# A change to a kernel

A Trainium2 kernel in raw Bass. Each change is traced through the code before it is run; then its result is given, and at the end why.

## The inputs

From the reference program:

~~~python
kernel_name = 'mk_cond_resid_d4_seqx_r2_f6d737'
~~~

The reference program's inputs, by name, type and shape:

~~~text
x: float32 [8, 512, 512]
cond_1024: float32 [8, 512]
L0_cond_W_z: float32 [512, 512]
L0_cond_U_z: float32 [512, 512]
L0_cond_C_z: float32 [512, 512]
L0_cond_b_z: float32 [512]
L0_cond_W_r: float32 [512, 512]
L0_cond_U_r: float32 [512, 512]
L0_cond_C_r: float32 [512, 512]
L0_cond_b_r: float32 [512]
L0_cond_W: float32 [512, 512]
L0_cond_U: float32 [512, 512]
L0_cond_C: float32 [512, 512]
L0_cond_b: float32 [512]
L1_cond_conv_b: float32 [512]
L1_cond_Wp: float32 [512, 128]
L1_cond_bp: float32 [128]
L1_cond_Ws: float32 [512, 64]
L1_cond_bs: float32 [64]
L1_cond_A_log: float32 [64]
L1_cond_dt_log: float32 [64]
L1_cond_Wo: float32 [64, 512]
L1_cond_bo: float32 [512]
L2_cond_W: float32 [512, 1024]
L2_cond_b: float32 [512]
L2_cond_alpha: float32 [512]
L3_cond_base_up: float32 [512, 512]
L3_cond_base_down: float32 [512, 512]
L3_cond_ln_gamma: float32 [512]
L3_cond_ln_beta: float32 [512]
L3_cond_W1: float32 [512, 512]
L3_cond_bias1: float32 [512]
L3_cond_W2: float32 [512, 16384]
L3_cond_bias2: float32 [16384]
~~~

## The kernel

This version passes the check below. Parts that the changes do not touch are left out, as marked.

~~~python
import concourse.bass as bass
from concourse import mybir
from contextlib import ExitStack
B, T, E, P = 8, 512, 512, 128
KT = E // P
STEPS = 16
TOK = STEPS * B
CHUNKS = T // STEPS
TAPS = B
HIST = (TAPS - 1) * B
N1 = 64
RANK = 8
LR = RANK * B
PIECES = 4 * RANK
SLOTS = 4
PARTS = 3
GR, GZ, GH, GG = range(4)
(V_BZ, V_BR, V_B, V_CONVB, V_BO, V_L2B, V_ALPHA, V_GAMMA, V_BETA, V_BIAS1) = range(10)
V_BIAS2 = 10 * KT
V_COND = V_BIAS2 + PIECES * KT
V_ALL = V_COND + KT * B
(S_BPB, S_BPC, S_BS, S_ALOG, S_DTLOG) = range(5)
LN_EPS = 1e-5
SERIES = 7
K_L0, K_L2 = 11, 3
K_SOFT = 6 + SERIES
K_L1 = K_SOFT + 5
K_F = 2
def four_layer_kernel(nc, x_in, w_stage, w2_in, w_proj, vecs_in, cond_in, wp_in, ws_in, wo_in, small_in, out):
    fp32, bf16 = mybir.dt.float32, mybir.dt.bfloat16
    ALU, ACT, AX = mybir.AluOpType, mybir.ActivationFunctionType, mybir.AxisListType
    with ExitStack() as ctx:
        def sb(name, shape, dt=fp32):
            return ctx.enter_context(nc.sbuf_tensor(name, shape, dt))
        def bank(name):
            return ctx.enter_context(nc.psum_tensor(name, [P, 512], fp32))
        def sem(name):
            return ctx.enter_context(nc.semaphore(name))
        U = sb("U", [P, 4, PARTS, KT, E], bf16)
        PW = sb("PW", [P, 6, KT, E])
        W_R, W_Z, W_H, W_G, W_DOWN, W_UP = range(6)
        WP = sb("WP", [P, KT, 2 * N1])
        WS = sb("WS", [P, KT, N1])
        WO = sb("WO", [N1, E])
# ... lines 45 to 51 left out
        leak = sb("leak", [P, KT])
# ... lines 53 to 67 left out
        HS = sb("HS", [P, PARTS, KT, B])
        RH = sb("RH", [P, PARTS, KT, B])
        HG = sb("HG", [P, PARTS, KT, B])
        SR, SZ, SH, SG = (sb(n, [P, KT, B]) for n in ("SR", "SZ", "SH", "SG"))
        RT, ZT, HT, GT = (sb(n, [P, KT, B]) for n in ("RT", "ZT", "HT", "GT"))
        ZC, ZH, HL, GX, GP = (sb(n, [P, KT, B]) for n in ("ZC", "ZH", "HL", "GX", "GP"))
        X = sb("X", [P, 2, KT, TOK])
        X1 = sb("X1", [P, 2, KT, HIST + TOK])
        F = sb("F", [P, 4, PARTS, KT, TOK])
        CONV = sb("CONV", [P, KT, TOK])
        CM = sb("CM", [P, 2, TOK])
        X2 = sb("X2", [P, KT, TOK])
        X3 = sb("X3", [P, KT, TOK])
        MT = sb("MT", [P, KT, TOK])
        OUTB = sb("OUTB", [P, KT, TOK])
# ... lines 83 to 85 left out
        VV = sb("VV", [N1, B, STEPS])
        YS = sb("YS", [N1, B, STEPS])
        UM = sb("UM", [LR, TOK])
        VM = sb("VM", [LR, TOK])
        A = [bank("A0"), bank("A1")]
        Z, G = bank("Z"), bank("G")
        C0, C1, C2, C3 = (bank(f"C{i}") for i in range(4))
# ... lines 93 to 117 left out
        lrt_evac = sem("lrt_evac")
        pro_abs = sem("pro_abs")
        pro_sig = sem("pro_sig")
        preA_done = sem("preA_done")
        preZ_done = sem("preZ_done")
        preG_done = sem("preG_done")
        sumA_done = sem("sumA_done")
        sumZ_done = sem("sumZ_done")
        sumG_done = sem("sumG_done")
        r_ready = sem("r_ready")
        z_ready = sem("z_ready")
        hh_ready = sem("hh_ready")
        gate_ready = sem("gate_ready")
        gp_ready = sem("gp_ready")
        hg_new = sem("hg_new")
        rh_ready = sem("rh_ready")
        h_ready = sem("h_ready")
        hg_ready = sem("hg_ready")
        x1_added = sem("x1_added")
        x3_added = sem("x3_added")
        conv_mul = sem("conv_mul")
        conv_added = sem("conv_added")
        x2_init = sem("x2_init")
        chain_l0 = sem("chain_l0")
        chain_l2 = sem("chain_l2")
        chain_l1 = sem("chain_l1")
        chain_f = sem("chain_f")
        chain_fg = sem("chain_fg")
# ... lines 146 to 157 left out
        F_R = sem("F_R")
        F_Z = sem("F_Z")
        F_H = sem("F_H")
        projG_done = sem("projG_done")
        F_G = sem("F_G")
# ... lines 163 to 176 left out
            def __init__(self, base):
                self.base, self.n = base, 0
            def next(self):
                self.n += 1
                return self.base + self.n
        HSh = HS[:, :, :, :].bitcast(bf16).rearrange("p g k (b two) -> p g k b two", two=2)
        RHh = RH[:, :, :, :].bitcast(bf16).rearrange("p g k (b two) -> p g k b two", two=2)
        HGh = HG[:, :, :, :].bitcast(bf16).rearrange("p g k (b two) -> p g k b two", two=2)
        Fh = F[:, :, :, :, :].bitcast(bf16).rearrange("p a g m (n two) -> p a g m n two", two=2)
        def vec(i):
            return vecs[:, i * KT:(i + 1) * KT]
        condT = vecs[:, V_COND:V_COND + KT * B].rearrange("p (k b) -> p k b", b=B)
        HALVES = ((0, slice(0, 2)), (1, slice(2, 4)))
        def over_b(v):
            return v.unsqueeze(2).to_broadcast([P, KT, B])
        def over_tok(v, n=KT):
            return v.unsqueeze(2).to_broadcast([P, n, TOK])
        def mask_tok():
            return batchmask[:, :].unsqueeze(1).to_broadcast([LR, STEPS, B])
        def on(i, first, last):
            return not isinstance(i, int) or first <= i <= last
        def at(i, n):
            return isinstance(i, int) and i == n
        def l0_on(i): return on(i, 0, CHUNKS - 1)
        def conv_on(i): return on(i, 1, CHUNKS)
        def l2_on(i): return on(i, 2, CHUNKS + 1)
        def l3_on(i): return on(i, 3, CHUNKS + 2)
        def l0_chunks(i):
            return min(i + 1, CHUNKS) if isinstance(i, int) else i + 1
        def w2_on(i): return isinstance(i, int) and i < 2
        HEAD = 4
        LAST = CHUNKS + 2
        def wavefront(eng, iteration):
            for i in range(HEAD):
                iteration(i, i % 2)
            with eng.Fori(HEAD // 2, CHUNKS // 2) as pair:
                iteration(2 * pair, 0)
                iteration(2 * pair + 1, 1)
            for i in range(CHUNKS, LAST + 1):
                iteration(i, i % 2)
        block = ctx.enter_context(nc.Block())
        @block.sync
        def _(sp):
            for n in range(SLOTS):
                sp.dma_start(stage[:, n, :, :], w_stage[n]).then_inc(piece_in[n], 16)
            for n in range(SLOTS, 2 * SLOTS):
                if n - SLOTS < 3:
                    sp.wait_ge(cond_prod_done, n - SLOTS + 1)
                else:
                    sp.wait_ge(split_done, 1)
                sp.dma_start(stage[:, n % SLOTS, :, :], w_stage[n]).then_inc(piece_in[n % SLOTS], 16)
            def load_w2(p, slot):
                sp.dma_start(stage[:, slot, :, :].rearrange("p k n -> p (k n)"), w2_in[bass.ds(p, 1), :, :].rearrange("a p n -> p (a n)")).then_inc(piece_in[slot], 16)
            sp.dma_start(X[:, 1, :, :], x_in[1]).then_inc(x_loaded[1], 16)
            for p in range(SLOTS):
                if p < 3:
                    sp.wait_ge(split_done, p + 2)
                else:
                    sp.wait_ge(h_prod_done, 1)
                load_w2(p, p)
            with sp.Fori(1, 4) as q:
                for j in range(SLOTS):
                    sp.wait_ge(w2_done, 4 * q + j - 3)
                    load_w2(4 * q + j, j)
            sp.wait_ge(x1_added, STEPS + 1)
            sp.dma_start(X[:, 0, :, :], x_in[2]).then_inc(x_loaded[0], 16)
            with sp.Fori(4, 8) as q:
                for j in range(SLOTS):
                    sp.wait_ge(w2_done, 4 * q + j - 3)
                    load_w2(4 * q + j, j)
            def iteration(i, par):
                if on(i, 2, CHUNKS - 2):
                    sp.wait_ge(x1_added, STEPS * i + 1)
                    load_x(i + 1, 1 - par)
                if l3_on(i):
                    sp.wait_ge(out_ready, i - 2)
                    sp.dma_start(chunk_of(out, i - 3), OUTB[:, :, :].rearrange("p k n -> p (k n)")).then_inc(stored, 16)
            def chunk_of(t, c):
                if isinstance(c, int):
                    return t[c].rearrange("p k n -> p (k n)")
                return t[bass.ds(c, 1), :, :, :].rearrange("a p k n -> p (a k n)")
            def load_x(c, par):
                sp.dma_start(X[:, par, :, :].rearrange("p k n -> p (k n)"), chunk_of(x_in, c)).then_inc(x_loaded[par], 16)
            for i in range(HEAD):
                iteration(i, i % 2)
            with sp.Fori(HEAD // 2, CHUNKS // 2 - 1) as pair:
                iteration(2 * pair, 0)
                iteration(2 * pair + 1, 1)
            for i in range(CHUNKS - 2, LAST + 1):
                iteration(i, i % 2)
            sp.wait_ge(stored, 16 * CHUNKS)
        @block.gpsimd
        def _(pool):
            pool.memset(identf[:, :], 0.0).then_inc(ident_set, 1)
            pool.memset(identb[:, :], 0.0).then_inc(ident_set, 1)
            pool.wait_ge(ident_set, 2)
            for m in (identf, identb):
                pool.affine_select(out=m[:, :], in_=m[:, :], compare_op=ALU.not_equal, fill=1.0, base=0,
                                   pattern=[[-1, P]], channel_multiplier=1).then_inc(idents, 1)
            pool.memset(X1[:, 0, :, 0:HIST], 0.0).then_inc(x1_added, 1)
            pool.memset(zeros[:, :], 0.0).then_inc(x3_added, 1)
            def step(i, par, t, khalf, tap):
                step0, step2 = STEPS * i + t, STEPS * (i - 2) + t
                if l2_on(i):
                    pool.wait_ge(hg_ready, step2 + 2)
                    pool.tensor_tensor(X3[:, :, bass.ds(t * B, B)], X2[:, :, bass.ds(t * B, B)], HG[:, 0, :, :],
                                       ALU.add).then_inc(x3_added, 1)
                if l0_on(i):
                    pool.wait_ge(h_ready, 2 * step0 + 4)
                    pool.tensor_tensor(X1[:, par, :, bass.ds(t * B + HIST, B)], X[:, par, :, bass.ds(t * B, B)],
                                       HS[:, 0, :, :], ALU.add).then_inc(x1_added, 1)
                if conv_on(i):
                    ks = slice(2 * khalf, 2 * khalf + 2)
                    weight = condT[:, ks, bass.ds(tap, 1)].to_broadcast([P, 2, TOK])
                    done = STEPS * (i - 1) + t
                    pool.wait_ge(conv_added, done + i)
                    pool.tensor_tensor(CM[:, :, :], X1[:, 1 - par, ks, bass.ds(tap * B, TOK)], weight,
                                       ALU.mult).then_inc(conv_mul, 1)
                    pool.wait_ge(conv_mul, done + 1)
                    pool.tensor_tensor(CONV[:, ks, :], CONV[:, ks, :], CM[:, :, :], ALU.add).then_inc(conv_added, 1)
            def iteration(i, par):
                if on(i, 1, CHUNKS + 1):
                    pool.wait_ge(x1_added, STEPS * l0_chunks(i - 1) + 1)
                if l2_on(i):
                    pool.tensor_tensor(X2[:, :, :], X1[:, par, :, HIST:HIST + TOK], over_tok(vec(V_BO)),
                                       ALU.add).then_inc(x2_init, 1)
                if conv_on(i):
                    if on(i, 2, LAST):
                        pool.tensor_copy(X1[:, 1 - par, :, 0:HIST], X1[:, par, :, TOK:TOK + HIST]).then_inc(hist_copied, 1)
                        pool.wait_ge(hist_copied, i - 1)
                    if on(i, 2, LAST):
                        pool.wait_ge(l1_proj_done, i - 1)
                    pool.tensor_tensor(CONV[:, :, :], over_tok(vec(V_CONVB)), over_tok(zeros[:, :]),
                                       ALU.add).then_inc(conv_added, 1)
                if l0_on(i) or l2_on(i):
                    if at(i, LAST):
                        return
                    for khalf in range(2):
                        with pool.Fori(0, TAPS) as tap:
                            step(i, par, TAPS * khalf + tap, khalf, tap)
            pool.wait_ge(vecs_loaded, 16)
            pool.wait_ge(x_loaded[0], 16)
            iteration(0, 0)
            pool.wait_ge(x_loaded[1], 16)
            for i in range(1, HEAD):
                iteration(i, i % 2)
            with pool.Fori(HEAD // 2, CHUNKS // 2) as pair:
                iteration(2 * pair, 0)
                iteration(2 * pair + 1, 1)
            for i in range(CHUNKS, CHUNKS + 2):
                iteration(i, i % 2)
        @block.scalar
        def _(act):
# ... lines 330 to 336 left out
            for dst, src in ((WP, wp_in), (WS, ws_in)):
                act.dma_start(dst[:, :, :], src).then_inc(l1w_in, 16)
            act.dma_start(WO[:, :], wo_in).then_inc(l1w_in, 16)
            act.wait_ge(ln_var, 1)
            act.activation(lns[:, 0:1], lns[:, 3:4], ACT.Sqrt).then_inc(ln_root, 1)
            act.preload_act_table_set("sigmoid_and_others")
            act.wait_ge(pro_abs, 1)
            act.activation(sp2[:, 1, :], sp2[:, 0, :], ACT.Sigmoid).then_inc(pro_sig, 1)
            for n, g in enumerate((GR, GZ, GH)):
                slot = (3, 0, 1)[n]
                act.wait_ge(piece_in[slot], 16 if n == 0 else 32)
                for k in range(KT):
                    act.activation(U[:, g, 0, k, :], stage[:, slot, k, :], ACT.Copy).then_inc(hi_done, 1)
# ... lines 350 to 353 left out
            for k in range(KT):
                act.activation(U[:, GG, 0, k, :], stage[:, 2, k, :], ACT.Copy).then_inc(hi_done, 1)
            for k in range(KT):
                act.wait_ge(rem_done, KT * 3 + k + 1)
                act.activation(U[:, GG, 1, k, :], stage[:, 2, k, :], ACT.Copy).then_inc(mid_done3, 1)
            act.wait_ge(h_pre_ready, 1)
            act.activation(hT[:, :, :], hpre[:, :, :], ACT.Gelu).then_inc(ht_ready, 1)
            act.preload_act_table_set("sigmoid_and_others")
            def step(i, t):
                step0, step2 = STEPS * i + t, STEPS * (i - 2) + t
                if l2_on(i):
                    act.wait_ge(sumG_done, step2 + 1)
                    act.activation(GT[:, :, :], SG[:, :, :], ACT.Sigmoid).then_inc(gate_ready, 1)
                    act.wait_ge(gp_ready, step2 + 1)
                    act.wait_ge(x3_added, step2 + 1)
                    act.activation(HG[:, 0, :, :], GP[:, :, :], ACT.Tanh).then_inc(hg_new, 1)
                if l0_on(i):
                    for j, ks in HALVES:
                        act.wait_ge(sumA_done, 4 * step0 + 1 + j)
                        act.activation(RT[:, ks, :], SR[:, ks, :], ACT.Sigmoid).then_inc(r_ready, 1)
                    act.wait_ge(sumZ_done, step0 + 1)
                    act.activation(ZT[:, :, :], SZ[:, :, :], ACT.Sigmoid).then_inc(z_ready, 1)
                    for j, ks in HALVES:
                        act.wait_ge(sumA_done, 4 * step0 + 3 + j)
                        act.activation(HT[:, ks, :], SH[:, ks, :], ACT.Tanh).then_inc(hh_ready, 1)
            def iteration(i, par):
                if l2_on(i):
                    act.wait_ge(l1_abs, i - 1)
                    act.activation(QS[:, :], AX1[:, :], ACT.Sigmoid).then_inc(l1_sig, 1)
                    act.wait_ge(l1_c, i - 1)
                    act.activation(CT[:, :], CL[:, :], ACT.Tanh).then_inc(l1_tanh, 1)
                if l3_on(i):
                    act.wait_ge(mid_done, i - 2)
                    act.activation(MT[:, :, :].rearrange("p k n -> p (k n)"), C2[:, :], ACT.Gelu).then_inc(mid_act, 1)
                    act.preload_act_table_set("sigmoid_and_others")
                if at(i, LAST):
                    return
                with act.Fori(0, STEPS // 4) as q:
                    for j in range(4):
                        step(i, 4 * q + j)
            wavefront(act, iteration)
        @block.vector
        def _(dve):
            dve.memset(HS[:, :, 0:2, :], 0.0).then_inc(h_ready, 1)
            dve.memset(HS[:, :, 2:4, :], 0.0).then_inc(h_ready, 1)
            dve.memset(YS[:, :, :], 0.0).then_inc(lr_evac, 1)
            dve.memset(decmask[:, :, :], 1.0).then_inc(lr_evac, 1)
            pro = Count(0)
# ... lines 402 to 406 left out
            dve.wait_ge(pro_chain, pro.next())
            dve.tensor_scalar(lns[:, 1:2], lns[:, 0:1], 1.0 / E, None, ALU.mult).then_inc(pro_chain, 1)
            dve.wait_ge(pro_chain, pro.next())
            dve.tensor_scalar(cond[:, :], cond[:, :], lns[:, 1:2], None, ALU.subtract).then_inc(pro_chain, 1)
            dve.wait_ge(pro_chain, pro.next())
            dve.tensor_tensor(lnsq[:, :], cond[:, :], cond[:, :], ALU.mult).then_inc(pro_chain, 1)
# ... lines 413 to 420 left out
            dve.wait_ge(pro_chain, pro.next())
            dve.tensor_scalar(lns[:, 2:3], lns[:, 2:3], 0.5, None, ALU.mult).then_inc(pro_chain, 1)
            dve.wait_ge(pro_chain, pro.next())
            dve.reciprocal(lns[:, 0:1], lns[:, 2:3]).then_inc(pro_chain, 1)
# ... lines 425 to 471 left out
            dve.tensor_tensor(cTg[:, :, :], C2[:, 0:KT * B].rearrange("p (k b) -> p k b", b=B),
                              over_b(vec(V_GAMMA)), ALU.mult).then_inc(pro_chain, 1)
            dve.wait_ge(pro_chain, pro.next())
            dve.tensor_tensor(cT[:, :, :], cTg[:, :, :], over_b(vec(V_BETA)), ALU.add).then_inc(ct_ready, 1)
            for g, v in ((GR, V_BR), (GZ, V_BZ), (GH, V_B)):
                dve.wait_ge(cond_prod_done, g + 1)
                bankg = (C0, C1, C3)[g]
                dve.tensor_tensor(vbias[:, g, :, :], bankg[:, 0:KT * B].rearrange("p (k b) -> p k b", b=B),
                                  over_b(vec(v)), ALU.add).then_inc(vb_ready, 1)
            def split_weights(n, g, slot):
                for k in range(KT):
                    dve.wait_ge(hi_done, KT * n + k + 1)
                    dve.tensor_tensor(stage[:, slot, k, :], stage[:, slot, k, :], U[:, g, 0, k, :], ALU.subtract).then_inc(rem_done, 1)
                for k in range(KT):
                    dve.wait_ge(mid_done3, KT * n + k + 1)
                    last = dve.tensor_tensor(U[:, g, 2, k, :], stage[:, slot, k, :], U[:, g, 1, k, :], ALU.subtract)
                last.then_inc(split_done, 1)
# ... lines 489 to 493 left out
            dve.tensor_tensor(hpre[:, :, :], C2[:, 64:64 + KT * B].rearrange("p (k b) -> p k b", b=B),
                              over_b(vec(V_BIAS1)), ALU.add).then_inc(h_pre_ready, 1)
            def reduce_parts(dst, src, n):
                return dve.tensor_reduce(dst, src[:, 0:n * PARTS * B].rearrange("p (m g b) -> p m b g", g=PARTS, b=B), AX.X, ALU.add)
            def step(i, t, j4):
                step0, step2 = STEPS * i + t, STEPS * (i - 2) + t
                l0, l2 = K_L0 * step0, K_L2 * step2
                if l2_on(i):
                    dve.wait_ge(preG_done, step2 + 1)
                    reduce_parts(SG[:, :, :], G, KT).then_inc(sumG_done, 1)
                    dve.tensor_tensor(HL[:, :, :], HG[:, 0, :, :], over_b(leak[:, :]), ALU.mult).then_inc(chain_l2, 1)
                    dve.wait_ge(gate_ready, step2 + 1)
                    dve.tensor_tensor(GX[:, :, :], GT[:, :, :], X2[:, :, bass.ds(t * B, B)], ALU.mult).then_inc(chain_l2, 1)
                    dve.wait_ge(chain_l2, l2 + 2)
                    dve.tensor_tensor(GP[:, :, :], GX[:, :, :], HL[:, :, :], ALU.add).then_inc(gp_ready, 1)
                if l0_on(i):
                    for j, ks in HALVES:
                        dve.wait_ge(preA_done, 4 * step0 + 1 + j)
                        reduce_parts(SR[:, ks, :], A[j], 2).then_inc(sumA_done, 1)
                if l0_on(i):
                    for j, ks in HALVES:
                        dve.wait_ge(r_ready, 2 * step0 + 1 + j)
                        dve.tensor_tensor(RH[:, 0, ks, :], RT[:, ks, :], HS[:, 0, ks, :], ALU.mult).then_inc(chain_l0, 1)
                    for j, ks in HALVES:
                        dve.wait_ge(chain_l0, l0 + 1 + j)
                        dve.tensor_tensor(RH[:, 1, ks, :], RH[:, 0, ks, :], RHh[:, 0, ks, :, 1], ALU.subtract).then_inc(chain_l0, 1)
                    for j, ks in HALVES:
                        dve.wait_ge(chain_l0, l0 + 3 + j)
                        dve.tensor_tensor(RH[:, 2, ks, :], RH[:, 1, ks, :], RHh[:, 1, ks, :, 1], ALU.subtract).then_inc(rh_ready, 1)
                if l2_on(i):
                    dve.wait_ge(hg_new, step2 + 1)
                    dve.tensor_tensor(HG[:, 1, :, :], HG[:, 0, :, :], HGh[:, 0, :, :, 1], ALU.subtract).then_inc(chain_l2, 1)
                    dve.wait_ge(chain_l2, l2 + 3)
                    dve.tensor_tensor(HG[:, 2, :, :], HG[:, 1, :, :], HGh[:, 1, :, :, 1], ALU.subtract).then_inc(hg_ready, 1)
                if l0_on(i):
                    dve.wait_ge(preZ_done, step0 + 1)
                    reduce_parts(SZ[:, :, :], Z, KT).then_inc(sumZ_done, 1)
                    dve.wait_ge(z_ready, step0 + 1)
                    dve.scalar_tensor_tensor(ZC[:, :, :], ZT[:, :, :], 1.0, HS[:, 0, :, :], ALU.subtract, ALU.mult).then_inc(chain_l0, 1)
                    for j, ks in HALVES:
                        dve.wait_ge(preA_done, 4 * step0 + 3 + j)
                        reduce_parts(SH[:, ks, :], A[j], 2).then_inc(sumA_done, 1)
                    for j, ks in HALVES:
                        dve.wait_ge(hh_ready, 2 * step0 + 1 + j)
                        dve.tensor_tensor(ZH[:, ks, :], ZT[:, ks, :], HT[:, ks, :], ALU.mult).then_inc(chain_l0, 1)
                    dve.wait_ge(x1_added, step0 + 1)
                    for j, ks in HALVES:
                        dve.wait_ge(chain_l0, l0 + 6 + j)
                        dve.tensor_tensor(HS[:, 0, ks, :], ZH[:, ks, :], ZC[:, ks, :], ALU.subtract).then_inc(chain_l0, 1)
                    for j, ks in HALVES:
                        dve.wait_ge(chain_l0, l0 + 8 + j)
                        dve.tensor_tensor(HS[:, 1, ks, :], HS[:, 0, ks, :], HSh[:, 0, ks, :, 1], ALU.subtract).then_inc(chain_l0, 1)
                    for j, ks in HALVES:
                        dve.wait_ge(chain_l0, l0 + 10 + j)
                        dve.tensor_tensor(HS[:, 2, ks, :], HS[:, 1, ks, :], HSh[:, 1, ks, :, 1], ALU.subtract).then_inc(h_ready, 1)
                if w2_on(i):
                    piece = STEPS * i + t
                    dve.wait_ge(w2_done, piece + 1)
                    dve.tensor_tensor(lowrank[:, bass.ds(piece, 1), :, :].rearrange("p a k b -> p (a k) b"),
                                      (C0, C1)[j4 % 2][:, 0:KT * B].rearrange("p (k b) -> p k b", b=B),
                                      vecs[:, bass.ds(piece * KT + V_BIAS2, KT)].unsqueeze(2).to_broadcast([P, KT, B]),
                                      ALU.add).then_inc(lr_evac, 1)
            def split_inputs(g, psum, bias, chain, base, ready):
                dve.tensor_tensor(F[:, g, 0, :, :].rearrange("p m (t b) -> p m t b", b=B),
                                  psum[:, :].rearrange("p (m t b) -> p m t b", m=KT, b=B), bias, ALU.add).then_inc(chain, 1)
                dve.wait_ge(chain, base + 1)
                dve.tensor_tensor(F[:, g, 1, :, :], F[:, g, 0, :, :], Fh[:, g, 0, :, :, 1], ALU.subtract).then_inc(chain, 1)
                dve.wait_ge(chain, base + 2)
                dve.tensor_tensor(F[:, g, 2, :, :], F[:, g, 1, :, :], Fh[:, g, 1, :, :, 1], ALU.subtract).then_inc(ready, 1)
            def vb(g):
                return vbias[:, g, :, :].unsqueeze(2).to_broadcast([P, KT, STEPS, B])
            def iteration(i, par):
                if at(i, 2):
                    dve.wait_ge(lr_evac, PIECES + 2)
                    for n, dst in ((1, B1[:, :, :, :]), (2, A2[:, :, :, :]), (0, A1B2[:, 0, :, :, :]), (3, A1B2[:, 1, :, :, :])):
                        dve.tensor_copy(dst, lowrank[:, n * RANK:(n + 1) * RANK, :, :].rearrange("p r k b -> p k r b")).then_inc(lr_packed, 1)
                if l2_on(i):
                    dve.wait_ge(l1_proj_done, i - 1)
                    ch = Count(K_L1 * (i - 2))
                    dve.tensor_scalar(XB[:, :], C3[0:N1, 0:TOK], small[:, S_BPB:S_BPB + 1], None, ALU.add).then_inc(chain_l1, 1)
                    dve.wait_ge(chain_l1, ch.next())
                    dve.tensor_scalar(RL[:, :], XB[:, :], 0.0, None, ALU.max).then_inc(chain_l1, 1)
# ... lines 576 to 617 left out
                if l3_on(i):
# ... lines 619 to 621 left out
                    dve.scalar_tensor_tensor(OUTB[:, :, :].rearrange("p k n -> p (k n)"), X3[:, :, :].rearrange("p k n -> p (k n)"), 2.0,
                                             C2[:, :], ALU.mult, ALU.add).then_inc(out_ready, 1)
                if at(i, 2):
                    for n, dst in ((0, A1T), (1, B2T)):
                        dve.wait_ge(lrt_done, n + 1)
                        dve.tensor_copy(dst[:, :], (Z, G)[n][0:LR, :]).then_inc(lrt_evac, 1)
                if at(i, LAST):
                    return
# ... lines 630 to 632 left out
            wavefront(dve, iteration)
        @block.tensor
        def _(pe):
            def project(dst, weights, moving, start=True, stop=True):
                for m in range(KT):
                    for k in range(KT):
                        last = pe.matmul(dst(m), weights(k, m), moving(k), start=start and m == 0 and k == 0,
                                         stop=stop and k == KT - 1, skip_group_check=True)
                return last
            def tile(t, m):
                return t[:, m * P:(m + 1) * P]
            pe.wait_ge(vecs_loaded, 16)
            for g in range(3):
                pe.wait_ge(piece_in[g], 16)
                bankg = (C0, C1, C3)[g]
                project(lambda m: bankg[:, m * B:(m + 1) * B], lambda k, m: tile(stage[:, g, k, :], m),
                        lambda k: condT[:, k, :]).then_inc(cond_prod_done, 1)
            pe.wait_ge(idents, 2)
            pe.wait_ge(ln_ready, 1)
# ... lines 652 to 655 left out
            def hidden():
                pe.wait_ge(ct_ready, 1)
                pe.wait_ge(piece_in[3], 32)
                project(lambda m: C2[:, 64 + m * B:64 + (m + 1) * B], lambda k, m: tile(stage[:, 3, k, :], m),
                        lambda k: cT[:, k, :], ).then_inc(h_prod_done, 1)
            def product(g, moving, banks, done, inject_t, ready=None, values=None, prepare=None):
                for kh in range(2):
                    if kh == 1 and ready is not None:
                        pe.wait_ge(ready, values[1])
                    for psum, ms in banks:
                        for m in ms:
                            for k in (2 * kh, 2 * kh + 1):
                                for u in range(PARTS):
                                    at_col = (m - ms[0]) * PARTS * B
                                    last = pe.matmul(psum[:, at_col:at_col + PARTS * B], U[:, g, u, k, m * P:(m + 1) * P],
                                                     moving[:, :, k, :, 1], start=m == ms[0] and k == 0 and u == 0,
                                                     stop=k == KT - 1 and u == PARTS - 1, skip_group_check=True)
                        if kh == 1:
                            last.then_inc(done, 1)
                    if kh == 0:
                        for psum, ms in banks:
                            rhs = Fh[:, g, :, ms[0]:ms[-1] + 1, bass.ds(inject_t * B, B), 1].rearrange("p g m b -> p m g b")
                            pe.matmul(psum[:, 0:len(ms) * PARTS * B], identb[:, :], rhs, start=False, stop=False,
                                      skip_group_check=True)
                        if prepare is not None:
                            prepare()
            halves = ((A[0], (0, 1)), (A[1], (2, 3)))
            whole_z, whole_g = ((Z, (0, 1, 2, 3)),), ((G, (0, 1, 2, 3)),)
            def step(i, t, j4, quarter):
                step0, step2 = STEPS * i + t, STEPS * (i - 2) + t
                values = [None, None]
                def snap_values():
                    values[:] = [pe.snap(2 * step0 + 1), pe.snap(2 * step0 + 2)]
                if l2_on(i):
                    pe.wait_ge(hg_ready, step2 + 1)
                    product(GG, HGh, whole_g, preG_done, t, prepare=snap_values if l0_on(i) else None)
                elif l0_on(i):
                    snap_values()
                if l0_on(i):
                    pe.wait_ge(h_ready, values[0])
                    product(GR, HSh, halves, preA_done, t, h_ready, values)
                    product(GZ, HSh, whole_z, preZ_done, t)
                    pe.wait_ge(rh_ready, values[0])
                    product(GH, RHh, halves, preA_done, t, rh_ready, values)
                if w2_on(i):
                    piece = STEPS * i + t
                    pe.wait_ge(piece_in[j4], 16 * (4 * i + 3) + 16 * quarter)
                    pe.wait_ge(lr_evac, piece + 1)
                    project(lambda m: (C0, C1)[j4 % 2][:, m * B:(m + 1) * B], lambda k, m: tile(stage[:, j4, k, :], m),
                            lambda k: hT[:, k, :]).then_inc(w2_done, 1)
            def iteration(i, par):
                if at(i, 2):
# ... lines 708 to 713 left out
                if l2_on(i):
                    pe.wait_ge(conv_added, (STEPS + 1) * (i - 1))
                    if at(i, 2):
                        pe.wait_ge(l1w_in, 48)
# ... lines 718 to 760 left out
                if l0_on(i):
                    if at(i, 0):
                        pe.wait_ge(w_proj_in[2], 16)
                    if on(i, 2, LAST):
                        pe.wait_ge(l1_evac, i - 1)
                    project(lambda m: tile(C3, m), lambda k, m: tile(PW[:, W_H, k, :], m), lambda k: X[:, par, k, :]).then_inc(projH_done, 1)
                if l2_on(i):
                    pe.wait_ge(F_R, l0_chunks(i))
# ... lines 769 to 774 left out
                if l3_on(i):
# ... lines 776 to 780 left out
                    last.then_inc(v_done, 1)
                    if at(i, 3):
                        pe.wait_ge(w_proj_in[5], 16)
                    project(lambda m: tile(C2, m), lambda k, m: tile(PW[:, W_UP, k, :], m), lambda k: MT[:, k, :], stop=False)
                if l2_on(i):
                    if at(i, 2):
                        pe.wait_ge(w_proj_in[3], 16)
                    pe.wait_ge(x2_ready, i - 1)
                    project(lambda m: tile(C0, m), lambda k, m: tile(PW[:, W_G, k, :], m), lambda k: X2[:, k, :]).then_inc(projG_done, 1)
                if l3_on(i):
                    pe.wait_ge(v_masked, i - 2)
                    for m in range(KT):
                        if m == 0 and l0_on(i):
# ... lines 794 to 818 left out
            def x_count(i, par):
                return 8 * (i - par) + 16
            wavefront(pe, iteration)
_OUT = (CHUNKS, P, KT, TOK)
def kernel(**inputs):
# ... lines 824 to 828 left out
    def rows(w):
        return w.reshape(KT, P, -1).transpose(1, 0, 2)
    def column(v):
        return v.reshape(KT, P).T
# ... lines 833 to 849 left out
    for name, v in laid.items():
        v = _np.ascontiguousarray(v)
        arrays[name + "_dram"] = v
        args.append(nc.dram_tensor(name + "_dram", v.shape, _mybir.dt.from_np(v.dtype), kind="ExternalInput").ap())
    args.append(nc.dram_tensor("out_dram", _OUT, _mybir.dt.float32, kind="ExternalOutput").ap())
# ... lines 855 to 859 left out
~~~

## The check

Each version is built for the chip and then run in the instruction-level simulator with its race detector on. The run must end, and the outputs must be finite and agree with the reference within bounds. A version can fail by a data race, a semaphore race, a deadlock, NaN or inf, wrong values, a read of memory that it has not written, or a refusal by the build. The simulator fills memory that was never written with NaN and refuses most reads of bytes that still belong to an earlier tile.

## Change 1, to the kernel above

~~~diff
--- before.py
+++ after.py
@@ -22,7 +22,6 @@
 (S_BPB, S_BPC, S_BS, S_ALOG, S_DTLOG) = range(5)
 LN_EPS = 1e-5
 SERIES = 7
-K_L0, K_L2 = 11, 3
 K_SOFT = 6 + SERIES
 K_L1 = K_SOFT + 5
 K_F = 2
@@ -118,28 +117,37 @@
         lrt_evac = sem("lrt_evac")
         pro_abs = sem("pro_abs")
         pro_sig = sem("pro_sig")
-        preA_done = sem("preA_done")
+        preR_done = [sem(f"preR_done{j}") for j in range(2)]
+        preH_done = [sem(f"preH_done{j}") for j in range(2)]
         preZ_done = sem("preZ_done")
         preG_done = sem("preG_done")
-        sumA_done = sem("sumA_done")
+        sumR_done = [sem(f"sumR_done{j}") for j in range(2)]
+        sumH_done = [sem(f"sumH_done{j}") for j in range(2)]
         sumZ_done = sem("sumZ_done")
         sumG_done = sem("sumG_done")
-        r_ready = sem("r_ready")
+        r_ready = [sem(f"r_ready{j}") for j in range(2)]
         z_ready = sem("z_ready")
-        hh_ready = sem("hh_ready")
+        hh_ready = [sem(f"hh_ready{j}") for j in range(2)]
         gate_ready = sem("gate_ready")
         gp_ready = sem("gp_ready")
         hg_new = sem("hg_new")
-        rh_ready = sem("rh_ready")
-        h_ready = sem("h_ready")
+        rh_ready = [sem(f"rh_ready{j}") for j in range(2)]
+        h_ready = [sem(f"h_ready{j}") for j in range(2)]
         hg_ready = sem("hg_ready")
         x1_added = sem("x1_added")
         x3_added = sem("x3_added")
         conv_mul = sem("conv_mul")
         conv_added = sem("conv_added")
         x2_init = sem("x2_init")
-        chain_l0 = sem("chain_l0")
-        chain_l2 = sem("chain_l2")
+        rh_new = [sem(f"rh_new{j}") for j in range(2)]
+        rh_rem = [sem(f"rh_rem{j}") for j in range(2)]
+        zc_done = sem("zc_done")
+        zh_done = [sem(f"zh_done{j}") for j in range(2)]
+        h_new = [sem(f"h_new{j}") for j in range(2)]
+        h_rem = [sem(f"h_rem{j}") for j in range(2)]
+        hl_done = sem("hl_done")
+        gx_done = sem("gx_done")
+        hg_rem = sem("hg_rem")
         chain_l1 = sem("chain_l1")
         chain_f = sem("chain_f")
         chain_fg = sem("chain_fg")
@@ -277,14 +285,6 @@
             pool.memset(zeros[:, :], 0.0).then_inc(x3_added, 1)
             def step(i, par, t, khalf, tap):
                 step0, step2 = STEPS * i + t, STEPS * (i - 2) + t
-                if l2_on(i):
-                    pool.wait_ge(hg_ready, step2 + 2)
-                    pool.tensor_tensor(X3[:, :, bass.ds(t * B, B)], X2[:, :, bass.ds(t * B, B)], HG[:, 0, :, :],
-                                       ALU.add).then_inc(x3_added, 1)
-                if l0_on(i):
-                    pool.wait_ge(h_ready, 2 * step0 + 4)
-                    pool.tensor_tensor(X1[:, par, :, bass.ds(t * B + HIST, B)], X[:, par, :, bass.ds(t * B, B)],
-                                       HS[:, 0, :, :], ALU.add).then_inc(x1_added, 1)
                 if conv_on(i):
                     ks = slice(2 * khalf, 2 * khalf + 2)
                     weight = condT[:, ks, bass.ds(tap, 1)].to_broadcast([P, 2, TOK])
@@ -294,6 +294,15 @@
                                        ALU.mult).then_inc(conv_mul, 1)
                     pool.wait_ge(conv_mul, done + 1)
                     pool.tensor_tensor(CONV[:, ks, :], CONV[:, ks, :], CM[:, :, :], ALU.add).then_inc(conv_added, 1)
+                if l2_on(i):
+                    pool.wait_ge(hg_ready, step2 + 2)
+                    pool.tensor_tensor(X3[:, :, bass.ds(t * B, B)], X2[:, :, bass.ds(t * B, B)], HG[:, 0, :, :],
+                                       ALU.add).then_inc(x3_added, 1)
+                if l0_on(i):
+                    pool.wait_ge(h_ready[0], step0 + 2)
+                    pool.wait_ge(h_ready[1], step0 + 2)
+                    pool.tensor_tensor(X1[:, par, :, bass.ds(t * B + HIST, B)], X[:, par, :, bass.ds(t * B, B)],
+                                       HS[:, 0, :, :], ALU.add).then_inc(x1_added, 1)
             def iteration(i, par):
                 if on(i, 1, CHUNKS + 1):
                     pool.wait_ge(x1_added, STEPS * l0_chunks(i - 1) + 1)
@@ -360,22 +369,23 @@
             act.activation(hT[:, :, :], hpre[:, :, :], ACT.Gelu).then_inc(ht_ready, 1)
             act.preload_act_table_set("sigmoid_and_others")
             def step(i, t):
-                step0, step2 = STEPS * i + t, STEPS * (i - 2) + t
-                if l2_on(i):
-                    act.wait_ge(sumG_done, step2 + 1)
+                now0 = act.snap(STEPS * i + t + 1) if l0_on(i) else None
+                now2 = act.snap(STEPS * (i - 2) + t + 1) if l2_on(i) else None
+                if l2_on(i):
+                    act.wait_ge(sumG_done, now2)
                     act.activation(GT[:, :, :], SG[:, :, :], ACT.Sigmoid).then_inc(gate_ready, 1)
-                    act.wait_ge(gp_ready, step2 + 1)
-                    act.wait_ge(x3_added, step2 + 1)
+                    act.wait_ge(x3_added, now2)
+                    act.wait_ge(gp_ready, now2)
                     act.activation(HG[:, 0, :, :], GP[:, :, :], ACT.Tanh).then_inc(hg_new, 1)
                 if l0_on(i):
                     for j, ks in HALVES:
-                        act.wait_ge(sumA_done, 4 * step0 + 1 + j)
-                        act.activation(RT[:, ks, :], SR[:, ks, :], ACT.Sigmoid).then_inc(r_ready, 1)
-                    act.wait_ge(sumZ_done, step0 + 1)
+                        act.wait_ge(sumR_done[j], now0)
+                        act.activation(RT[:, ks, :], SR[:, ks, :], ACT.Sigmoid).then_inc(r_ready[j], 1)
+                    act.wait_ge(sumZ_done, now0)
                     act.activation(ZT[:, :, :], SZ[:, :, :], ACT.Sigmoid).then_inc(z_ready, 1)
                     for j, ks in HALVES:
-                        act.wait_ge(sumA_done, 4 * step0 + 3 + j)
-                        act.activation(HT[:, ks, :], SH[:, ks, :], ACT.Tanh).then_inc(hh_ready, 1)
+                        act.wait_ge(sumH_done[j], now0)
+                        act.activation(HT[:, ks, :], SH[:, ks, :], ACT.Tanh).then_inc(hh_ready[j], 1)
             def iteration(i, par):
                 if l2_on(i):
                     act.wait_ge(l1_abs, i - 1)
@@ -394,8 +404,8 @@
             wavefront(act, iteration)
         @block.vector
         def _(dve):
-            dve.memset(HS[:, :, 0:2, :], 0.0).then_inc(h_ready, 1)
-            dve.memset(HS[:, :, 2:4, :], 0.0).then_inc(h_ready, 1)
+            dve.memset(HS[:, :, 0:2, :], 0.0).then_inc(h_ready[0], 1)
+            dve.memset(HS[:, :, 2:4, :], 0.0).then_inc(h_ready[1], 1)
             dve.memset(YS[:, :, :], 0.0).then_inc(lr_evac, 1)
             dve.memset(decmask[:, :, :], 1.0).then_inc(lr_evac, 1)
             pro = Count(0)
@@ -496,56 +506,57 @@
             def reduce_parts(dst, src, n):
                 return dve.tensor_reduce(dst, src[:, 0:n * PARTS * B].rearrange("p (m g b) -> p m b g", g=PARTS, b=B), AX.X, ALU.add)
             def step(i, t, j4):
-                step0, step2 = STEPS * i + t, STEPS * (i - 2) + t
-                l0, l2 = K_L0 * step0, K_L2 * step2
-                if l2_on(i):
-                    dve.wait_ge(preG_done, step2 + 1)
+                now0 = dve.snap(STEPS * i + t + 1) if l0_on(i) else None
+                now2 = dve.snap(STEPS * (i - 2) + t + 1) if l2_on(i) else None
+                if l2_on(i):
+                    dve.wait_ge(preG_done, now2)
                     reduce_parts(SG[:, :, :], G, KT).then_inc(sumG_done, 1)
-                    dve.tensor_tensor(HL[:, :, :], HG[:, 0, :, :], over_b(leak[:, :]), ALU.mult).then_inc(chain_l2, 1)
-                    dve.wait_ge(gate_ready, step2 + 1)
-                    dve.tensor_tensor(GX[:, :, :], GT[:, :, :], X2[:, :, bass.ds(t * B, B)], ALU.mult).then_inc(chain_l2, 1)
-                    dve.wait_ge(chain_l2, l2 + 2)
+                    dve.tensor_tensor(HL[:, :, :], HG[:, 0, :, :], over_b(leak[:, :]), ALU.mult).then_inc(hl_done, 1)
+                    dve.wait_ge(gate_ready, now2)
+                    dve.tensor_tensor(GX[:, :, :], GT[:, :, :], X2[:, :, bass.ds(t * B, B)], ALU.mult).then_inc(gx_done, 1)
+                    dve.wait_ge(hl_done, now2)
+                    dve.wait_ge(gx_done, now2)
                     dve.tensor_tensor(GP[:, :, :], GX[:, :, :], HL[:, :, :], ALU.add).then_inc(gp_ready, 1)
                 if l0_on(i):
                     for j, ks in HALVES:
-                        dve.wait_ge(preA_done, 4 * step0 + 1 + j)
-                        reduce_parts(SR[:, ks, :], A[j], 2).then_inc(sumA_done, 1)
-                if l0_on(i):
-                    for j, ks in HALVES:
-                        dve.wait_ge(r_ready, 2 * step0 + 1 + j)
-                        dve.tensor_tensor(RH[:, 0, ks, :], RT[:, ks, :], HS[:, 0, ks, :], ALU.mult).then_inc(chain_l0, 1)
-                    for j, ks in HALVES:
-                        dve.wait_ge(chain_l0, l0 + 1 + j)
-                        dve.tensor_tensor(RH[:, 1, ks, :], RH[:, 0, ks, :], RHh[:, 0, ks, :, 1], ALU.subtract).then_inc(chain_l0, 1)
-                    for j, ks in HALVES:
-                        dve.wait_ge(chain_l0, l0 + 3 + j)
-                        dve.tensor_tensor(RH[:, 2, ks, :], RH[:, 1, ks, :], RHh[:, 1, ks, :, 1], ALU.subtract).then_inc(rh_ready, 1)
-                if l2_on(i):
-                    dve.wait_ge(hg_new, step2 + 1)
-                    dve.tensor_tensor(HG[:, 1, :, :], HG[:, 0, :, :], HGh[:, 0, :, :, 1], ALU.subtract).then_inc(chain_l2, 1)
-                    dve.wait_ge(chain_l2, l2 + 3)
+                        dve.wait_ge(preR_done[j], now0)
+                        reduce_parts(SR[:, ks, :], A[j], 2).then_inc(sumR_done[j], 1)
+                    for j, ks in HALVES:
+                        dve.wait_ge(r_ready[j], now0)
+                        dve.tensor_tensor(RH[:, 0, ks, :], RT[:, ks, :], HS[:, 0, ks, :], ALU.mult).then_inc(rh_new[j], 1)
+                    for j, ks in HALVES:
+                        dve.wait_ge(rh_new[j], now0)
+                        dve.tensor_tensor(RH[:, 1, ks, :], RH[:, 0, ks, :], RHh[:, 0, ks, :, 1], ALU.subtract).then_inc(rh_rem[j], 1)
+                    for j, ks in HALVES:
+                        dve.wait_ge(rh_rem[j], now0)
+                        dve.tensor_tensor(RH[:, 2, ks, :], RH[:, 1, ks, :], RHh[:, 1, ks, :, 1], ALU.subtract).then_inc(rh_ready[j], 1)
+                if l2_on(i):
+                    dve.wait_ge(hg_new, now2)
+                    dve.tensor_tensor(HG[:, 1, :, :], HG[:, 0, :, :], HGh[:, 0, :, :, 1], ALU.subtract).then_inc(hg_rem, 1)
+                    dve.wait_ge(hg_rem, now2)
                     dve.tensor_tensor(HG[:, 2, :, :], HG[:, 1, :, :], HGh[:, 1, :, :, 1], ALU.subtract).then_inc(hg_ready, 1)
                 if l0_on(i):
-                    dve.wait_ge(preZ_done, step0 + 1)
+                    dve.wait_ge(preZ_done, now0)
                     reduce_parts(SZ[:, :, :], Z, KT).then_inc(sumZ_done, 1)
-                    dve.wait_ge(z_ready, step0 + 1)
-                    dve.scalar_tensor_tensor(ZC[:, :, :], ZT[:, :, :], 1.0, HS[:, 0, :, :], ALU.subtract, ALU.mult).then_inc(chain_l0, 1)
-                    for j, ks in HALVES:
-                        dve.wait_ge(preA_done, 4 * step0 + 3 + j)
-                        reduce_parts(SH[:, ks, :], A[j], 2).then_inc(sumA_done, 1)
-                    for j, ks in HALVES:
-                        dve.wait_ge(hh_ready, 2 * step0 + 1 + j)
-                        dve.tensor_tensor(ZH[:, ks, :], ZT[:, ks, :], HT[:, ks, :], ALU.mult).then_inc(chain_l0, 1)
-                    dve.wait_ge(x1_added, step0 + 1)
-                    for j, ks in HALVES:
-                        dve.wait_ge(chain_l0, l0 + 6 + j)
-                        dve.tensor_tensor(HS[:, 0, ks, :], ZH[:, ks, :], ZC[:, ks, :], ALU.subtract).then_inc(chain_l0, 1)
-                    for j, ks in HALVES:
-                        dve.wait_ge(chain_l0, l0 + 8 + j)
-                        dve.tensor_tensor(HS[:, 1, ks, :], HS[:, 0, ks, :], HSh[:, 0, ks, :, 1], ALU.subtract).then_inc(chain_l0, 1)
-                    for j, ks in HALVES:
-                        dve.wait_ge(chain_l0, l0 + 10 + j)
-                        dve.tensor_tensor(HS[:, 2, ks, :], HS[:, 1, ks, :], HSh[:, 1, ks, :, 1], ALU.subtract).then_inc(h_ready, 1)
+                    dve.wait_ge(z_ready, now0)
+                    dve.scalar_tensor_tensor(ZC[:, :, :], ZT[:, :, :], 1.0, HS[:, 0, :, :], ALU.subtract, ALU.mult).then_inc(zc_done, 1)
+                    dve.wait_ge(x1_added, now0)
+                    dve.wait_ge(zc_done, now0)
+                    for j, ks in HALVES:
+                        dve.wait_ge(preH_done[j], now0)
+                        reduce_parts(SH[:, ks, :], A[j], 2).then_inc(sumH_done[j], 1)
+                    for j, ks in HALVES:
+                        dve.wait_ge(hh_ready[j], now0)
+                        dve.tensor_tensor(ZH[:, ks, :], ZT[:, ks, :], HT[:, ks, :], ALU.mult).then_inc(zh_done[j], 1)
+                    for j, ks in HALVES:
+                        dve.wait_ge(zh_done[j], now0)
+                        dve.tensor_tensor(HS[:, 0, ks, :], ZH[:, ks, :], ZC[:, ks, :], ALU.subtract).then_inc(h_new[j], 1)
+                    for j, ks in HALVES:
+                        dve.wait_ge(h_new[j], now0)
+                        dve.tensor_tensor(HS[:, 1, ks, :], HS[:, 0, ks, :], HSh[:, 0, ks, :, 1], ALU.subtract).then_inc(h_rem[j], 1)
+                    for j, ks in HALVES:
+                        dve.wait_ge(h_rem[j], now0)
+                        dve.tensor_tensor(HS[:, 2, ks, :], HS[:, 1, ks, :], HSh[:, 1, ks, :, 1], ALU.subtract).then_inc(h_ready[j], 1)
                 if w2_on(i):
                     piece = STEPS * i + t
                     dve.wait_ge(w2_done, piece + 1)
@@ -633,8 +644,8 @@
             wavefront(dve, iteration)
         @block.tensor
         def _(pe):
-            def project(dst, weights, moving, start=True, stop=True):
-                for m in range(KT):
+            def project(dst, weights, moving, start=True, stop=True, tiles=range(KT)):
+                for m in tiles:
                     for k in range(KT):
                         last = pe.matmul(dst(m), weights(k, m), moving(k), start=start and m == 0 and k == 0,
                                          stop=stop and k == KT - 1, skip_group_check=True)
@@ -658,11 +669,11 @@
                 pe.wait_ge(piece_in[3], 32)
                 project(lambda m: C2[:, 64 + m * B:64 + (m + 1) * B], lambda k, m: tile(stage[:, 3, k, :], m),
                         lambda k: cT[:, k, :], ).then_inc(h_prod_done, 1)
-            def product(g, moving, banks, done, inject_t, ready=None, values=None, prepare=None):
+            def product(g, moving, banks, inject_t, ready=None, now=None, prepare=None):
                 for kh in range(2):
                     if kh == 1 and ready is not None:
-                        pe.wait_ge(ready, values[1])
-                    for psum, ms in banks:
+                        pe.wait_ge(ready, now)
+                    for psum, ms, done in banks:
                         for m in ms:
                             for k in (2 * kh, 2 * kh + 1):
                                 for u in range(PARTS):
@@ -673,30 +684,30 @@
                         if kh == 1:
                             last.then_inc(done, 1)
                     if kh == 0:
-                        for psum, ms in banks:
+                        for psum, ms, done in banks:
                             rhs = Fh[:, g, :, ms[0]:ms[-1] + 1, bass.ds(inject_t * B, B), 1].rearrange("p g m b -> p m g b")
                             pe.matmul(psum[:, 0:len(ms) * PARTS * B], identb[:, :], rhs, start=False, stop=False,
                                       skip_group_check=True)
                         if prepare is not None:
                             prepare()
-            halves = ((A[0], (0, 1)), (A[1], (2, 3)))
-            whole_z, whole_g = ((Z, (0, 1, 2, 3)),), ((G, (0, 1, 2, 3)),)
+            halves_r = ((A[0], (0, 1), preR_done[0]), (A[1], (2, 3), preR_done[1]))
+            halves_h = ((A[0], (0, 1), preH_done[0]), (A[1], (2, 3), preH_done[1]))
+            whole_z, whole_g = ((Z, (0, 1, 2, 3), preZ_done),), ((G, (0, 1, 2, 3), preG_done),)
             def step(i, t, j4, quarter):
-                step0, step2 = STEPS * i + t, STEPS * (i - 2) + t
-                values = [None, None]
-                def snap_values():
-                    values[:] = [pe.snap(2 * step0 + 1), pe.snap(2 * step0 + 2)]
-                if l2_on(i):
-                    pe.wait_ge(hg_ready, step2 + 1)
-                    product(GG, HGh, whole_g, preG_done, t, prepare=snap_values if l0_on(i) else None)
+                now = [None]
+                def snap_now():
+                    now[0] = pe.snap(STEPS * i + t + 1)
+                if l2_on(i):
+                    pe.wait_ge(hg_ready, STEPS * (i - 2) + t + 1)
+                    product(GG, HGh, whole_g, t, prepare=snap_now if l0_on(i) else None)
                 elif l0_on(i):
-                    snap_values()
+                    snap_now()
                 if l0_on(i):
-                    pe.wait_ge(h_ready, values[0])
-                    product(GR, HSh, halves, preA_done, t, h_ready, values)
-                    product(GZ, HSh, whole_z, preZ_done, t)
-                    pe.wait_ge(rh_ready, values[0])
-                    product(GH, RHh, halves, preA_done, t, rh_ready, values)
+                    pe.wait_ge(h_ready[0], now[0])
+                    product(GR, HSh, halves_r, t, h_ready[1], now[0])
+                    product(GZ, HSh, whole_z, t)
+                    pe.wait_ge(rh_ready[0], now[0])
+                    product(GH, RHh, halves_h, t, rh_ready[1], now[0])
                 if w2_on(i):
                     piece = STEPS * i + t
                     pe.wait_ge(piece_in[j4], 16 * (4 * i + 3) + 16 * quarter)
@@ -781,12 +792,16 @@
                     last.then_inc(v_done, 1)
                     if at(i, 3):
                         pe.wait_ge(w_proj_in[5], 16)
-                    project(lambda m: tile(C2, m), lambda k, m: tile(PW[:, W_UP, k, :], m), lambda k: MT[:, k, :], stop=False)
+                    project(lambda m: tile(C2, m), lambda k, m: tile(PW[:, W_UP, k, :], m), lambda k: MT[:, k, :], stop=False,
+                            tiles=(0, 1))
                 if l2_on(i):
                     if at(i, 2):
                         pe.wait_ge(w_proj_in[3], 16)
                     pe.wait_ge(x2_ready, i - 1)
                     project(lambda m: tile(C0, m), lambda k, m: tile(PW[:, W_G, k, :], m), lambda k: X2[:, k, :]).then_inc(projG_done, 1)
+                if l3_on(i):
+                    project(lambda m: tile(C2, m), lambda k, m: tile(PW[:, W_UP, k, :], m), lambda k: MT[:, k, :], stop=False,
+                            tiles=(2, 3))
                 if l3_on(i):
                     pe.wait_ge(v_masked, i - 2)
                     for m in range(KT):
~~~

### Trace

1. The diff, hunk by hunk.
 - Constants: `K_L0, K_L2` go.
 - Semaphores: eight go (`preA_done`, `sumA_done`, scalar `r_ready`, `hh_ready`, `rh_ready`, `h_ready`, `chain_l0`, `chain_l2`). Thirteen pairs and four singles come in.
 - Pool `step`: the convolution pair moves ahead of the X3 and X1 adds. The X1 add waits on both `h_ready` halves.
 - Scalar `step`: snapped `now0` and `now2`, per-half semaphores, and the `x3_added` and `gp_ready` waits swapped.
 - Vector: the memsets feed `h_ready[0]` and `h_ready[1]`. `step` uses the new names, and the `x1_added` and `zc_done` waits sit before the SH reductions.
 - Tensor: `project` gains `tiles`, `product` carries its done semaphore per bank, and `step` has one snapped value.
 - Tensor `iteration`: the `W_UP` product into C2 is split into tiles (0, 1) and, after `projG_done`, tiles (2, 3).

2. Names and count. `K_L0`, `K_L2` and the removed semaphores have no remaining printed use. Net growth is 30 - 8 = 22 semaphores, against the 256 on the core, of which some are reserved. The printed declarations leave ample room. Some semaphore and `iteration` lines are left out, and the verdict does not lean on them.

3. `h_ready[j]` values. The memset gives 1. Step s increments each half once, so it stands at s+2 afterwards. The tensor engine at step 0 waits for 1, which is the memset, and at step 17 for 18, which is 1 plus the 17 steps 0 to 16. At step 8191 it waits for 8192. The pool waits `step0 + 2`, the state after the same step. Each value corresponds to one increment by one engine.

4. `preR_done[j]`, `sumR_done[j]`, `r_ready[j]`, `rh_new[j]`, `rh_rem[j]`, `rh_ready[j]`, and the H versions: each has one increment per step and no initial one, and each wait is for `step0 + 1`. On layer 2, `hl_done`, `gx_done` and `hg_rem` likewise match `step2 + 1`. `hg_ready` keeps its tensor wait of step2+1 and pool wait of step2+2.

5. Does a per-half wait lose an ordering that the shared count gave? Take bank A[1] between GR and GH. GH writes A[0] and A[1] after `rh_ready[0]`. Before issuing the instruction that gives it, the vector engine passed `r_ready[1]`, which scalar gives only after `sumR_done[1]`. So both reductions have finished reading. The next step's GR writes A[1] after `h_ready[0]`. Vector has by then passed `hh_ready[1]`, so `sumH_done[1]` was reached. No collision in A.

6. HS overwrite. `HS[:, 0, ks, :]` is written after `preZ_done`, both `preH_done`, `zc_done`, `x1_added` and `zh_done[j]`. The GR and GZ reads of HSh precede GH on the tensor queue, where matmuls complete in program order. The ZC read of HS is closed by `zc_done`. RH0's read of HS is closed by `rh_new[j]`. The pool's read at step s-1 is closed by `dve.wait_ge(x1_added, now0)`, since the memset gives 1 and step s-1 brings s+1.

7. Same-engine read-after-write on vector, which the Trainium skill's vector page says needs a semaphore. RH1 after RH0 waits `rh_new[j]`, and RH2 after RH1 waits `rh_rem[j]`. HS0 reads ZH and ZC after `zh_done[j]` and `zc_done`. HS1 and HS2 wait `h_new[j]` and `h_rem[j]`. GP reads HL and GX after both their semaphores. HG2 waits `hg_rem`. Next step's ZC reads HS0, whose h_new waits were passed one step earlier. Every pair has its wait.

8. Scalar overwrites. RT is rewritten after the next `sumR_done[j]`, issued behind the earlier `rh_new[j]` wait. ZT follows the next `sumZ_done`, behind `zh_done`. HG0 follows `gp_ready` (HL done), `x3_added` (pool read done) and `sumG_done` (tensor read done). Swapping two waits on one queue leaves their conjunction the same.

9. Does the earlier `x1_added` wait on vector close a cycle? At step s it needs the pool's add of step s-1. That needs `h_ready` and `hg_ready` of step s-1, both already given by vector. Ahead of it the pool now runs conv, which waits only on `conv_added` and `conv_mul`, the pool's own counts. At a chunk edge, `l1_proj_done` is awaited before the steps, as it was. No cycle.

10. Conv moved ahead: the values. At iteration i, 17(i-1) adds are complete plus the init. The wait `done + i` equals 17(i-1)+1+t. For i=1, t=0 it is 1, for i=2, t=15 it is 33, and for i=512, t=15 it is 8703. All are reached by earlier conv adds.

11. Conv moved ahead: the bytes. It reads `X1[:, 1 - par]`, covered by `x1_added >= STEPS * l0_chunks(i - 1) + 1` and by `hist_copied`. The X1 add writes `par`, a different slot. CONV is released by `l1_proj_done`, already awaited before the CONV init. condT is covered by `vecs_loaded`.

12. Did conv's old place at the end of a step order something else? The X3 add of t=15 reads X2, and the next iteration's init writes X2. For i up to 511 the X1 add follows it and is awaited through `x1_added`. From i=512 to i=513 no X1 add exists, so the X2 init can directly follow the X3 add. That is a write after a read in one pool queue. The PSUM page gives strict FIFO, and by the GPSIMD page core k serves the same 16 partitions in both instructions, so each core finishes its read share first. The cross-core hazard that page warns of does not arise. How the detector treats this pair is the one residue.

13. Could `conv_added` have stood for completion of X3? Layer 3 at i=514 reads X3 written at i=513, where conv is off, so conv cannot be its only guard there. The exact wait is left out.

14. Split `W_UP`. The first call has start at m=0, k=0, clearing C2's bits on all quadrants. It then writes columns 0 to 255. The second has `m == 0` never true, so start is false. Columns 256 to 511 have clear bits, so k=0 overwrites and k=1 to 3 accumulate, by the PSUM page. Between the two, the printed code writes only C0. The later masked product comes after both.

15. Is MT still held for tiles 2 and 3? The scalar engine rewrites MT after the next `mid_done`, whose matmuls follow on the tensor queue. The `x2_ready` wait now precedes tiles 2 and 3, yet it already preceded the `v_masked` part. C2's reader needs that later part, so no new dependency arises.

16. `product` unpacking. All four bank tuples have three fields. Calls pass `t` as `inject_t`, and `ready` and `now` positionally for GR and GH. `now[0]` is filled by `prepare` in the GG product's kh=0 or by the `elif`, before first use. Vector and scalar hold at most two snapped values per step. The tensor engine held two before, in the same loop form, so register pressure looks modest.

17. Weighing. No fault follows from the printed lines. The riskiest new access is the X2 init right behind the last X3 add at i=513, closed by pool FIFO order on each core's own partitions. Next is the start-less C2 half, closed by the clear at m=0. The forecast is that the version passes.

Verdict before the run: it passes the check (chance of passing: 88 in 100).

### Result

The version failed with a data race.

~~~text
RaceCondition: Single-core race (core 0)
WRITE(X2) without proper synchronization with prior op READ(X2) which is Pool instruction #2145, but this WRITE is only synchronized with Pool instructions through #2143.
Prior Instruction I-993 :  PL TensorTensor out=[dt.float32@X3_set:R[Pool_tmp_1002][[512, 128], [128, 4], [1, 8]]] in=[dt.float32@X2_set:R[Pool_tmp_1000][[512, 128], [128, 4], [1, 8]], dt.float32@HG_set:[[96, 128], [1, 32]]] op=AluOpType.add  update:S[x3_added]++1
Current Instruction I-1007 :  PL TensorTensor wait:S[x1_added]>=513 out=[dt.float32@X2_set:[[512, 128], [1, 512]]] in=[dt.float32@X1_set+792:[[1472, 128], [184, 4], [1, 128]], dt.float32@vecs_set+16:[[200, 128], [1, 4], [0, 128]]] op=AluOpType.add  update:S[x2_init]++1
~~~

## Trying a fix

With `CHUNKS` = 512 / 16 = 32, the message's write waiting for `x1_added` >= 513 is the X2 init of iteration 33. The prior read, Pool #2145, is the X3 add at t=15 of iteration 32, where layer 0 is off and no X1 add follows. The change put the convolution pair first: #2143 is its multiply, closed by the `conv_mul` wait, #2144 the CONV add, and #2145 the X3 add. Before, the X3 add preceded that multiply, whose wait covered it. Step 12 saw the pair but trusted queue order. A completion wait is needed. `x3_added` stands at 1 + 16 * 31 = 497 after iteration 32, so waiting for `STEPS * (i - 2) + 1` before the init supplies it and keeps the new order.

~~~diff
--- before.py
+++ after.py
@@ -308,4 +308,5 @@
                     pool.wait_ge(x1_added, STEPS * l0_chunks(i - 1) + 1)
                 if l2_on(i):
+                    pool.wait_ge(x3_added, STEPS * (i - 2) + 1)
                     pool.tensor_tensor(X2[:, :, :], X1[:, par, :, HIST:HIST + TOK], over_tok(vec(V_BO)),
                                        ALU.add).then_inc(x2_init, 1)
~~~

The wait covers the last X3 add before every X2 init. It asks for 1 at iteration 2, which the `zeros` memset gives, and 497 at iteration 33, which earlier Pool adds give, so it cannot deadlock. Other iterations were already covered by `x1_added`. The added register arithmetic in the Pool loop is small. The main risk is a hidden fault in iterations 33 or 34, where layer 3 still reads X3 through left-out lines. Chance of passing: 90 in 100.

The patched version passed the check.

The run confirms that the missing completion wait was the only fault the check meets; the patched version was not run on a chip. The patch supplies it and keeps the new order. Iteration 33 alone needs it, so `if at(i, CHUNKS + 1)` could guard it. The forecast's "reads X3 through left-out lines" is too broad: the `OUTB` read of X3 is printed. The lines just before it are left out, so which wait covers it cannot be checked here.

## Why change 1 failed

The check's rule, from the message, is that queue order alone does not synchronize two pool instructions that overwrite and read the same bytes: a wait or an explicit drain has to cover the earlier one. Before the change the `conv_mul` wait did so by accident of order, and in iterations up to 32 the `x1_added` wait does.

On a chip this pair looks harmless: both operands span 128 partitions from the same start, and the GPSIMD page lets a core begin an instruction only after finishing its share of the previous one. That is an inference from the page, not run.

The trace in hindsight. Step 12 found the exact pair, then closed it with "strict FIFO" and each core's own partitions. That argument concerns the chip; the check is a race detector, and the step left its treatment as "the one residue". The printed kernel showed the need: pool waits on its own `conv_added` before it rewrites CM, a write after a read like this one. It also waits on its own `conv_mul`, `hist_copied` and `ident_set` before it reads what it wrote, all between instructions on the same partitions. Asking which wait covers the X3 add once it is last in the step would have shown none. Step 17 repeated the closure.

The trace also took CHUNKS as 512. Step 12's pair is at iterations 32 and 33, and step 13's are 33 and 34. In step 3 the last step is 511 and waits for 512, not 8191 and 8192. In step 10 the last conv iteration is 32, with wait 17·31 + 1 + 15 = 543, not 8703.

To carry over. When instructions on one pool queue are reordered, list for each one moved last which later wait used to cover its completion, including in the tail iterations where a neighbour is switched off. For this race detector, close an overwrite between two instructions on the pool queue by a semaphore wait that covers the earlier one, and not by FIFO order.
